# A change to a kernel

A Trainium2 kernel in Tile for eight cores. Each change is traced through the code before it is run; then its result is given, and at the end why.

## The reference

~~~python
import numpy as np
import jax
import jax.numpy as jnp
def _softmax(x, axis=-1):
    return jax.nn.softmax(x, axis=axis)
def _gelu(x):
    return jax.nn.gelu(x, approximate=True)
def _silu(x):
    return jax.nn.silu(x)
def _sigmoid(x):
    return jax.nn.sigmoid(x)
def _layernorm(x, axis=-1, eps=1e-05):
    m = jnp.mean(x, axis=axis, keepdims=True)
    v = jnp.var(x, axis=axis, keepdims=True)
    return (x - m) / jnp.sqrt(v + eps)
def _scatter_add(tgt, idx, src, axis=0):
    return tgt.at[idx].add(src)
def _segment_sum(src, seg, n):
    return jax.ops.segment_sum(src, seg, n)
kernel_name = 'mk_cond_seq_d1_seqx_r4_b30a02'
def setup_float32(seed: int=0):
    np.random.seed(seed)
    _w = jnp.asarray
    def _rec_inputs():
        import jax
        import jax.numpy as jnp
        _rk = jax.random.key(0)
        x = 7.22e-05 + 1 * jax.random.normal(jax.random.fold_in(_rk, 1), (2, 1024, 256), jnp.float32)
        _lenS = 1024 - jax.random.randint(jax.random.fold_in(_rk, 7), (2,), 0, max(1, 1024 // 4) + 1, jnp.int32)
        _lenS2 = 1024 - jax.random.randint(jax.random.fold_in(_rk, 8), (2,), 0, max(1, 1024 // 4) + 1, jnp.int32)
        cond_1024 = 0.0061147 + 1.02565 * jax.random.normal(jax.random.fold_in(_rk, 11), (2, 256), jnp.float32)
        return (x, cond_1024)
    x, cond_1024 = _rec_inputs()
    def _L0_cond_setup():
        import jax, jax.numpy as jnp
        import numpy as np
        DIM = 256
        MLP_RATIO = 4
        EPS = 1e-06
        def rmsnorm(x, w):
            return x * jax.lax.rsqrt(jnp.mean(x * x, axis=-1, keepdims=True) + EPS) * w
        def film(x, cond, w, b):
            ss = cond @ w + b
            scale, shift = jnp.split(ss, 2, axis=-1)
            return x * (1.0 + scale[:, None, :]) + shift[:, None, :]
        key = jax.random.key(0)
        ks = jax.random.split(key, 16)
        B, N, D = (4, 512, DIM)
        H = D * MLP_RATIO
        s = lambda fan_in: 1.0 / np.sqrt(fan_in)
        return {'x': jax.random.normal(ks[0], (B, N, D), jnp.float32), 'cond': jax.random.normal(ks[1], (B, D), jnp.float32), 'norm1_w': jnp.ones((D,), jnp.float32), 'film1_w': jax.random.normal(ks[2], (D, 2 * D), jnp.float32) * s(D), 'film1_b': jnp.zeros((2 * D,), jnp.float32), 'q_w': jax.random.normal(ks[3], (D, D), jnp.float32) * s(D), 'q_b': jnp.zeros((D,), jnp.float32), 'k_w': jax.random.normal(ks[4], (D, D), jnp.float32) * s(D), 'k_b': jnp.zeros((D,), jnp.float32), 'v_w': jax.random.normal(ks[5], (D, D), jnp.float32) * s(D), 'v_b': jnp.zeros((D,), jnp.float32), 'proj_w': jax.random.normal(ks[6], (D, D), jnp.float32) * s(D), 'proj_b': jnp.zeros((D,), jnp.float32), 'norm2_w': jnp.ones((D,), jnp.float32), 'film2_w': jax.random.normal(ks[7], (D, 2 * D), jnp.float32) * s(D), 'film2_b': jnp.zeros((2 * D,), jnp.float32), 'mlp_w1': jax.random.normal(ks[8], (D, H), jnp.float32) * s(D), 'mlp_b1': jnp.zeros((H,), jnp.float32), 'mlp_w2': jax.random.normal(ks[9], (H, D), jnp.float32) * s(H), 'mlp_b2': jnp.zeros((D,), jnp.float32)}
    _L0_cond_all = _L0_cond_setup()
    _L0_cond_in = {k: v for k, v in _L0_cond_all.items() if k in ('norm1_w', 'film1_w', 'film1_b', 'q_w', 'q_b', 'k_w', 'k_b', 'v_w', 'v_b', 'proj_w', 'proj_b', 'norm2_w', 'film2_w', 'film2_b', 'mlp_w1', 'mlp_b1', 'mlp_w2', 'mlp_b2')}
    del _L0_cond_all
    return {'x': x, 'cond_1024': cond_1024, 'L0_cond_norm1_w': _L0_cond_in['norm1_w'], 'L0_cond_film1_w': _L0_cond_in['film1_w'], 'L0_cond_film1_b': _L0_cond_in['film1_b'], 'L0_cond_q_w': _L0_cond_in['q_w'], 'L0_cond_q_b': _L0_cond_in['q_b'], 'L0_cond_k_w': _L0_cond_in['k_w'], 'L0_cond_k_b': _L0_cond_in['k_b'], 'L0_cond_v_w': _L0_cond_in['v_w'], 'L0_cond_v_b': _L0_cond_in['v_b'], 'L0_cond_proj_w': _L0_cond_in['proj_w'], 'L0_cond_proj_b': _L0_cond_in['proj_b'], 'L0_cond_norm2_w': _L0_cond_in['norm2_w'], 'L0_cond_film2_w': _L0_cond_in['film2_w'], 'L0_cond_film2_b': _L0_cond_in['film2_b'], 'L0_cond_mlp_w1': _L0_cond_in['mlp_w1'], 'L0_cond_mlp_b1': _L0_cond_in['mlp_b1'], 'L0_cond_mlp_w2': _L0_cond_in['mlp_w2'], 'L0_cond_mlp_b2': _L0_cond_in['mlp_b2']}
def reference_float32(x, cond_1024, L0_cond_norm1_w, L0_cond_film1_w, L0_cond_film1_b, L0_cond_q_w, L0_cond_q_b, L0_cond_k_w, L0_cond_k_b, L0_cond_v_w, L0_cond_v_b, L0_cond_proj_w, L0_cond_proj_b, L0_cond_norm2_w, L0_cond_film2_w, L0_cond_film2_b, L0_cond_mlp_w1, L0_cond_mlp_b1, L0_cond_mlp_w2, L0_cond_mlp_b2):
    import jax
    import jax.numpy as jnp
    def _L0_cond_ref(x, cond, norm1_w, film1_w, film1_b, q_w, q_b, k_w, k_b, v_w, v_b, proj_w, proj_b, norm2_w, film2_w, film2_b, mlp_w1, mlp_b1, mlp_w2, mlp_b2):
        import jax, jax.numpy as jnp
        import numpy as np
        DIM = 256
        MLP_RATIO = 4
        EPS = 1e-06
        def rmsnorm(x, w):
            return x * jax.lax.rsqrt(jnp.mean(x * x, axis=-1, keepdims=True) + EPS) * w
        def film(x, cond, w, b):
            ss = cond @ w + b
            scale, shift = jnp.split(ss, 2, axis=-1)
            return x * (1.0 + scale[:, None, :]) + shift[:, None, :]
        B, N, D = x.shape
        x_in = x
        h = film(rmsnorm(x, norm1_w), cond, film1_w, film1_b)
        Q = h @ q_w + q_b
        K = h @ k_w + k_b
        V = h @ v_w + v_b
        scores = jnp.einsum('bnd,bmd->bnm', Q, K) * D ** (-0.5)
        attn = jax.nn.softmax(scores, axis=-1)
        out = jnp.einsum('bnm,bmd->bnd', attn, V)
        x = x_in + (out @ proj_w + proj_b)
        x_in = x
        h = film(rmsnorm(x, norm2_w), cond, film2_w, film2_b)
        h = jax.nn.gelu(h @ mlp_w1 + mlp_b1, approximate=False) @ mlp_w2 + mlp_b2
        return x_in + h
    x = _L0_cond_ref(x, cond_1024, L0_cond_norm1_w, L0_cond_film1_w, L0_cond_film1_b, L0_cond_q_w, L0_cond_q_b, L0_cond_k_w, L0_cond_k_b, L0_cond_v_w, L0_cond_v_b, L0_cond_proj_w, L0_cond_proj_b, L0_cond_norm2_w, L0_cond_film2_w, L0_cond_film2_b, L0_cond_mlp_w1, L0_cond_mlp_b1, L0_cond_mlp_w2, L0_cond_mlp_b2)
    return x
_drawn_inputs = setup_float32
def setup_float32(seed=0):
    import zlib
    import numpy as np
    out = dict(_drawn_inputs(seed))
    spreads = {'L0_cond_norm1_w': (1.0, 0.2),
     'L0_cond_film1_b': (0.0, 0.1),
     'L0_cond_q_b': (0.0, 0.1),
     'L0_cond_k_b': (0.0, 0.1),
     'L0_cond_v_b': (0.0, 0.1),
     'L0_cond_proj_b': (0.0, 0.1),
     'L0_cond_norm2_w': (1.0, 0.2),
     'L0_cond_film2_b': (0.0, 0.1),
     'L0_cond_mlp_b1': (0.0, 0.1),
     'L0_cond_mlp_b2': (0.0, 0.1)}
    factors = {}
    for name, (base, spread) in spreads.items():
        noise = np.random.default_rng([zlib.crc32(name.encode()), seed]).standard_normal(out[name].shape)
        drawn = base * np.exp(spread * noise) if base else spread * noise
        out[name] = jnp.asarray(drawn.astype(out[name].dtype))
    for name, factor in factors.items():
        out[name] = (out[name] * factor).astype(out[name].dtype)
    return out
def setup_inputs():
    return {k: jnp.asarray(v).astype(jnp.bfloat16) for k, v in setup_float32(0).items()}
def reference(**inputs):
    out = reference_float32(**{k: v.astype(jnp.float32) for k, v in inputs.items()})
    return jax.tree.map(lambda v: v.astype(jnp.bfloat16), out)
~~~

## The kernel

This version passes the check below.

~~~python
from concourse import bass, mybir
from concourse.libnrt import (
    PhysicalAddress,
    get_dma_mask_from_physical,
    logical_to_physical_core_id,
)
from concourse.masks import make_identity
F32 = mybir.dt.float32
BF16 = mybir.dt.bfloat16
ACT = mybir.ActivationFunctionType
ALU = mybir.AluOpType
AX = mybir.AxisListType
ENG = mybir.EngineType
PRE = "L0_cond_"
def input_shard_spec():
    return {"x": ("core_a", None, None), "cond_1024": ("core_a", None)}
def kernel(tc, ins, outs):
    nc = tc.nc
    out = outs[0]
    x = ins["x"]
    w = {k[len(PRE):]: v for k, v in ins.items() if k.startswith(PRE)}
    cond = ins["cond_1024"]
    with (
        tc.sbuf_pool(name="const", bufs=1) as cp,
        tc.sbuf_pool(name="junk", bufs=6) as jp,
        tc.psum_pool(name="pss", bufs=3) as pss,
        tc.psum_pool(name="psu", bufs=2) as psu,
        tc.psum_pool(name="psm", bufs=3) as psm,
        tc.manual_schedule(),
    ):
        every = cp.tile([128, 2, 7, 256], BF16, name="every")
        groups = [list(range(8))]
        condr = cp.tile([2, 128], BF16, name="condr")
        vecA = cp.tile([6, 128], BF16, name="vecA")
        qbr = cp.tile([4, 128], BF16, name="qbr")
        vecB = cp.tile([14, 128], BF16, name="vecB")
        rowb = cp.tile([128, 2, 256], BF16, name="rowb")
        xr = cp.tile([128, 8, 256], BF16, name="xr")
        own = xr
        wt = {}
        for name, cols in (("q_w", 256), ("k_w", 256), ("v_w", 256), ("proj_w", 256),
                           ("film1_w", 512), ("film2_w", 512), ("mlp_w1", 1024)):
            wt[name] = cp.tile([128, 2, cols], BF16, name=name)
        w2 = cp.tile([128, 8, 256], BF16, name="w2")
        def rows(ap, n):
            return ap[:].rearrange("(r c) -> r c", r=n)
        def wload(eng, name):
            eng.dma_start(out=wt[name][:], in_=w[name][:, :].rearrange("(k p) c -> p k c", p=128))
        wload(nc.scalar, "q_w")
        wload(nc.scalar, "k_w")
        nc.scalar.dma_start(out=condr[:], in_=cond[0, :].rearrange("(r c) -> r c", r=2))
        def film1(eng, half):
            eng.dma_start(out=wt["film1_w"][:, :, half * 256:(half + 1) * 256],
                          in_=w["film1_w"][:, half * 256:(half + 1) * 256].rearrange("(k p) c -> p k c", p=128))
        film1(nc.scalar, 0)
        nc.scalar.preload_act_table_set("natural_log_exp_and_others")
        pid = nc.sync.partition_id()
        for c in range(4):
            nc.sync.dma_start(
                out=xr[:, 2 * c:2 * c + 2, :],
                in_=x[0, bass.ds(((pid + c) % 4) * 256, 256), :].rearrange("(p t) d -> p t d", t=2),
            )
            if c == 1:
                film1(nc.sync, 1)
        wload(nc.sync, "v_w")
        wload(nc.sync, "proj_w")
        wload(nc.sync, "film2_w")
        wload(nc.sync, "mlp_w1")
        nc.sync.dma_start(out=w2[:], in_=w["mlp_w2"][:, :].rearrange("(k p) c -> p k c", p=128))
        wz = cp.tile([128, 512], BF16, name="wz")
        nc.vector.memset(wz[:], 0.0)
        ident = cp.tile([128, 128], BF16, name="ident")
        make_identity(nc, ident[:])
        onec = cp.tile([128, 1], BF16, name="onec")
        nc.vector.memset(onec[:], 1.0)
        epsb = cp.tile([128, 1], F32, name="epsb")
        nc.vector.memset(epsb[:], 1e-6)
        nc.gpsimd.dma_start(out=vecA[2:6, :], in_=rows(w["film1_b"], 4))
        nc.gpsimd.dma_start(out=vecA[0:2, :], in_=rows(w["norm1_w"], 2))
        nc.gpsimd.dma_start(out=qbr[0:2, :], in_=rows(w["q_b"], 2))
        nc.gpsimd.dma_start(out=qbr[2:4, :], in_=rows(w["v_b"], 2))
        def filler(pool, tag):
            p = pool.tile([128, 512], F32, name="wp", tag=tag)
            def fill(n, cols=128):
                for _ in range(n):
                    nc.tensor.matmul(p[:, :cols], lhsT=wz[:, :128], rhs=wz[:, :cols], start=True, stop=True)
            return fill
        with tc.collective(replica_groups=groups, shared_outs=[every[:]], sems=8) as cc:
            nc.gpsimd.dma_start(out=vecB[0:2, :], in_=rows(w["norm2_w"], 2))
            nc.gpsimd.dma_start(out=vecB[2:6, :], in_=rows(w["film2_b"], 4))
            nc.gpsimd.dma_start(out=vecB[6:14, :], in_=rows(w["mlp_b1"], 8))
            nc.gpsimd.dma_start(out=rowb[:, 0, :], in_=w["proj_b"][:].partition_broadcast(128))
            nc.gpsimd.dma_start(out=rowb[:, 1, :], in_=w["mlp_b2"][:].partition_broadcast(128))
            mhalf = cp.tile([128, 1], F32, name="mhalf")
            nc.gpsimd.memset(mhalf[:], -0.5)
            def transpose(dst_ps, src):
                nc.tensor.transpose(dst_ps, src, ident[: src.shape[0], : src.shape[0]])
            def columns(src, n, name):
                p = psm.tile([128, n], BF16, name="colp", tag="m")
                transpose(p[:], src[:])
                c = cp.tile([128, n], F32, name=name)
                nc.vector.tensor_copy(c[:], p[:])
                return c
            def wT(name, engine, pool=psm, tag="m"):
                p = pool.tile([128, 2, 256], BF16, name="wtp", tag=tag)
                for k in range(2):
                    for j in range(2):
                        transpose(p[:, k, j * 128:(j + 1) * 128], wt[name][:, j, k * 128:(k + 1) * 128])
                t = cp.tile([128, 2, 256], BF16, name=name + "T")
                engine(t[:], p[:])
                return t
            def merge(l, r, p, d):
                for j in range(2):
                    nc.tensor.matmul(p, lhsT=l[:, j, d * 128:(d + 1) * 128], rhs=r[:, j, :],
                                     start=(j == 0), stop=(j == 1))
            def film_mm(fw, condc, fps=None, cols=range(4)):
                if fps is None:
                    fps = psm.tile([128, 4], F32, name="fps", tag="m")
                for c in cols:
                    for k in range(2):
                        nc.tensor.matmul(fps[:, c:c + 1], lhsT=fw[:, k, c * 128:(c + 1) * 128],
                                         rhs=condc[:, k:k + 1], start=(k == 0), stop=(k == 1))
                return fps
            def film(fps, bias, nw, tag):
                ss = cp.tile([128, 4], F32, name="fss" + tag)
                nc.vector.tensor_tensor(out=ss[:], in0=fps, in1=bias, op=ALU.add)
                a = cp.tile([128, 2], F32, name="a" + tag)
                nc.vector.scalar_tensor_tensor(out=a[:], in0=ss[:, 0:2], scalar=1.0, in1=nw,
                                               op0=ALU.add, op1=ALU.mult)
                return a, ss[:, 2:4]
            def matvec(lhs, rhs):
                p = psm.tile([128, 2], F32, name="cps", tag="m")
                for m in range(2):
                    for k in range(2):
                        nc.tensor.matmul(p[:, m:m + 1], lhsT=lhs[:, k, m * 128:(m + 1) * 128],
                                         rhs=rhs[:, k:k + 1], start=(k == 0), stop=(k == 1))
                return p
            def sumsq_dve(dst, src, start=0.0):
                j = jp.tile([128, 256], BF16, name="jd", tag="jd")
                nc.vector.tensor_tensor_reduce(out=j[:], in0=src, in1=src, scale=1.0, scalar=start,
                                               op0=ALU.mult, op1=ALU.add, accum_out=dst)
            def sumsq_act(dst, src):
                j = jp.tile([128, 256], BF16, name="ja", tag="ja")
                nc.scalar.activation(out=j[:], in_=src, func=ACT.Square, accum_out=dst)
            def ln_ms(dst, ss):
                nc.scalar.activation(out=dst, in_=ss, func=ACT.Ln, scale=1.0 / 256, bias=epsb[:])
            def rstd_act(dst, lnv, ss):
                ln_ms(lnv, ss)
                nc.scalar.activation(out=dst, in_=lnv, func=ACT.Exp, scale=-0.5)
            xT = cp.tile([128, 2, 8, 128], BF16, name="xT")
            xn = cp.tile([128, 8, 256], BF16, name="xn")
            ssq = cp.tile([128, 8], F32, name="ssq")
            lnv = cp.tile([128, 8], F32, name="lnv")
            rr = cp.tile([128, 8], F32, name="rr")
            def scale_dve(t):
                nc.vector.tensor_scalar(xn[:, t, :], xr[:, t, :], rr[:, t:t + 1], None, op0=ALU.mult)
            def scale_act(t):
                nc.scalar.activation(out=xn[:, t, :], in_=xr[:, t, :], func=ACT.Copy, scale=rr[:, t:t + 1])
            def rstd_keys(c):
                rstd_act(rr[:, 2 * c:2 * c + 2], lnv[:, 2 * c:2 * c + 2], ssq[:, 2 * c:2 * c + 2])
            def xtrans_mm(c):
                p = psm.tile([128, 2, 2, 128], BF16, name="xtp", tag="m")
                for t in range(2):
                    for d in range(2):
                        transpose(p[:, d, t, :], xn[:, 2 * c + t, d * 128:(d + 1) * 128])
                return p
            def xtrans(c, copy):
                p = xtrans_mm(c)
                copy(xT[:, :, 2 * c:2 * c + 2, :], p[:])
            fill = filler(psu, "u")
            fill(4, 512)
            fill(3)
            wqT = wT("q_w", nc.vector.tensor_copy)
            sumsq_act(ssq[:, 0:1], xr[:, 0, :])
            sumsq_dve(ssq[:, 1:2], xr[:, 1, :])
            rstd_keys(0)
            cps = psm.tile([128, 2], BF16, name="condp", tag="m")
            transpose(cps[:], condr[:])
            condc = cp.tile([128, 2], BF16, name="condc")
            nc.vector.tensor_copy(condc[:], cps[:])
            p_wkT = psm.tile([128, 2, 256], BF16, name="wtp", tag="m")
            for k in range(2):
                for j in range(2):
                    transpose(p_wkT[:, k, j * 128:(j + 1) * 128], wt["k_w"][:, j, k * 128:(k + 1) * 128])
            vcA = columns(vecA, 6, "vcA")
            wkT = cp.tile([128, 2, 256], BF16, name="k_wT")
            nc.vector.tensor_copy(wkT[:], p_wkT[:])
            fill(5)
            gp = [pss.tile([128, 256], F32, name="gps", tag="s") for d in range(2)]
            fps1 = film_mm(wt["film1_w"], condc, cols=(0, 1))
            merge(wqT, wkT, gp[0][:], 0)
            ssa = cp.tile([128, 2], F32, name="ssa")
            nc.vector.tensor_tensor(out=ssa[:], in0=fps1[:, 0:2], in1=vcA[:, 2:4], op=ALU.add)
            a1 = cp.tile([128, 2], F32, name="a1")
            nc.vector.scalar_tensor_tensor(out=a1[:], in0=ssa[:], scalar=1.0, in1=vcA[:, 0:2],
                                           op0=ALU.add, op1=ALU.mult)
            fps1s = psm.tile([128, 4], F32, name="fps", tag="m")
            film_mm(wt["film1_w"], condc, fps1s, (2, 3))
            merge(wqT, wkT, gp[1][:], 1)
            qbc_ps = psm.tile([128, 4], BF16, name="qbp", tag="m")
            transpose(qbc_ps[:], qbr[:])
            sumsq_act(ssq[:, 2:3], xr[:, 2, :])
            for t in range(2):
                scale_dve(t)
            G = cp.tile([128, 2, 256], BF16, name="G")
            nc.scalar.activation(out=G[:, 0, :], in_=gp[0][:], func=ACT.Copy, scale=a1[:, 0:1])
            s1 = cp.tile([128, 2], F32, name="s1")
            nc.vector.tensor_tensor(out=s1[:], in0=fps1s[:, 2:4], in1=vcA[:, 4:6], op=ALU.add)
            s1b = cp.tile([128, 2], BF16, name="s1b")
            nc.vector.tensor_copy(s1b[:], s1[:])
            qbc = cp.tile([128, 4], F32, name="qbc")
            nc.vector.tensor_copy(qbc[:], qbc_ps[:])
            nc.vector.tensor_scalar(G[:, 1, :], gp[1][:], a1[:, 1:2], None, op0=ALU.mult)
            sumsq_act(ssq[:, 3:4], xr[:, 3, :])
            rstd_keys(1)
            p_x0 = xtrans_mm(0)
            cqp = matvec(wt["q_w"], s1b)
            nc.vector.tensor_copy(xT[:, :, 0:2, :], p_x0[:])
            cq = cp.tile([128, 2], BF16, name="cq")
            nc.vector.tensor_tensor(out=cq[:], in0=cqp[:], in1=qbc[:, 0:2], op=ALU.add)
            a1s = cp.tile([128, 2], F32, name="a1s")
            nc.vector.tensor_scalar(a1s[:], a1[:], 1.0 / 16, None, op0=ALU.mult)
            fill(2)
            p_wvT = psu.tile([128, 2, 256], BF16, name="wtp", tag="u")
            for k in range(2):
                for j in range(2):
                    transpose(p_wvT[:, k, j * 128:(j + 1) * 128], wt["v_w"][:, j, k * 128:(k + 1) * 128])
            PT = cp.tile([128, 2, 256], BF16, name="PT")
            pps = []
            for e in range(2):
                p = pss.tile([128, 256], F32, name="ptp", tag="s")
                for d in range(2):
                    nc.tensor.matmul(p[:], lhsT=G[:, d, e * 128:(e + 1) * 128], rhs=xT[:, d, 0:2, :],
                                     start=(d == 0), stop=(d == 1))
                pps.append(p)
                if e == 0:
                    gk = matvec(wkT, cq)
            cvp = matvec(wt["v_w"], s1b)
            for t in (5, 7):
                sumsq_act(ssq[:, t:t + 1], xr[:, t, :])
            wvT = cp.tile([128, 2, 256], BF16, name="v_wT")
            nc.scalar.activation(out=wvT[:], in_=p_wvT[:], func=ACT.Copy)
            nc.gpsimd.tensor_scalar(xn[:, 3, :], xr[:, 3, :], rr[:, 3:4], None, op0=ALU.mult)
            scale_dve(2)
            sumsq_dve(ssq[:, 6:7], xr[:, 6, :])
            sumsq_dve(ssq[:, 4:5], xr[:, 4, :])
            gcol = cp.tile([128, 2], F32, name="gcol")
            nc.vector.tensor_tensor(out=gcol[:], in0=gk[:], in1=a1s[:], op=ALU.mult)
            cv = cp.tile([128, 2], F32, name="cv")
            nc.vector.tensor_tensor(out=cv[:], in0=cvp[:], in1=qbc[:, 2:4], op=ALU.add)
            cvb = cp.tile([128, 2, 128], BF16, name="cvb")
            nc.gpsimd.tensor_copy(cvb[:], cv[:].unsqueeze(2).to_broadcast([128, 2, 128]))
            nc.scalar.activation(out=PT[:, 0, :], in_=pps[0][:], func=ACT.Identity,
                                 scale=a1s[:, 0:1], bias=gcol[:, 0:1])
            nc.vector.tensor_scalar(PT[:, 1, :], pps[1][:], a1s[:, 1:2], gcol[:, 1:2],
                                    op0=ALU.mult, op1=ALU.add)
            xtrans(1, nc.vector.tensor_copy)
            small = psm.tile([128, 20], F32, name="small", tag="m")
            film_mm(wt["film2_w"], condc, small[:, 16:20])
            nc.tensor.matmul(small[:, 0:14], lhsT=vecB[:], rhs=ident[:14, :14], start=True, stop=True)
            wvpp = psu.tile([128, 2, 256], F32, name="wvpp", tag="u")
            for d in range(2):
                merge(wvT, wt["proj_w"], wvpp[:, d, :], d)
            cyp = psm.tile([128, 256], F32, name="cyp", tag="m")
            for k in range(2):
                nc.tensor.matmul(cyp[:], lhsT=cvb[:, k, :], rhs=wt["proj_w"][:, k, :], start=(k == 0), stop=(k == 1))
            rstd_act(rr[:, 4:8], lnv[:, 4:8], ssq[:, 4:8])
            xres = cp.tile([128, 2, 256], F32, name="xres")
            cyb = cp.tile([128, 256], F32, name="cyb")
            AT = cp.tile([128, 2, 8, 128], BF16, name="AT")
            def score_tile():
                return pss.tile([128, 4, 128], F32, name="sp", tag="s")
            def scores(p, t, h, js=range(4)):
                for j in js:
                    for e in range(2):
                        nc.tensor.matmul(p[:, j, :], lhsT=xT[:, e, 4 * h + j, :], rhs=PT[:, e, t * 128:(t + 1) * 128],
                                         start=(j == 0 and e == 0), stop=(e == 1), skip_group_check=True)
            def exps(p, t, h):
                nc.scalar.activation(out=AT[:, t, 4 * h:4 * h + 4, :], in_=p[:], func=ACT.Exp)
            ups = [None, None]
            def values(t, h, js=None):
                if h == 0:
                    ups[t] = psu.tile([128, 256], F32, name="ups", tag="u")
                p = ups[t]
                for j in js or range(4 * h, 4 * h + 4):
                    for e in range(2):
                        nc.tensor.matmul(p[:, e * 128:(e + 1) * 128], lhsT=xn[:, j, e * 128:(e + 1) * 128], rhs=AT[:, t, j, :],
                                         start=(j == 0 and e == 0), stop=(j == 7), skip_group_check=True)
            def row_sums(t):
                for j in range(8):
                    nc.tensor.matmul(lps[:, t:t + 1], lhsT=AT[:, t, j, :], rhs=onec[:],
                                     start=(t == 0 and j == 0), stop=(j == 7), skip_group_check=True)
            s00 = score_tile()
            scores(s00, 0, 0)
            scale_dve(4)
            scale_act(5)
            scale_dve(6)
            scale_dve(7)
            vcB = cp.tile([128, 20], F32, name="vcB")
            nc.vector.tensor_copy(vcB[:, 0:14], small[:, 0:14])
            nc.vector.tensor_copy(vcB[:, 16:20], small[:, 16:20])
            cyc = cp.tile([128, 256], F32, name="cyc")
            nc.scalar.activation(out=cyc[:], in_=cyp[:], func=ACT.Copy)
            exps(s00, 0, 0)
            nc.gpsimd.tensor_tensor(out=cyb[:], in0=cyc[:], in1=rowb[:, 0, :], op=ALU.add)
            for t in range(2):
                nc.gpsimd.tensor_tensor(out=xres[:, t, :], in0=own[:, t, :], in1=cyb[:], op=ALU.add)
            xtrans(2, nc.vector.tensor_copy)
            xtrans(3, nc.vector.tensor_copy)
            s10 = score_tile()
            scores(s10, 1, 0)
            exps(s10, 1, 0)
            s01 = score_tile()
            scores(s01, 0, 1)
            exps(s01, 0, 1)
            a2, s2 = film(vcB[:, 16:20], vcB[:, 2:6], vcB[:, 0:2], "2")
            a2r = cp.tile([128, 2], F32, name="a2r")
            nc.vector.tensor_scalar(a2r[:], a2[:], 16.0, None, op0=ALU.mult)
            wvp = cp.tile([128, 2, 256], BF16, name="wvp")
            for d in range(2):
                nc.vector.tensor_scalar(wvp[:, d, :], wvpp[:, d, :], a1[:, d:d + 1], None, op0=ALU.mult)
            values(0, 0)
            s11 = score_tile()
            scores(s11, 1, 1, range(2))
            values(0, 1)
            lps = psm.tile([128, 4], F32, name="lps", tag="m")
            row_sums(0)
            scores(s11, 1, 1, range(2, 4))
            UT = cp.tile([128, 2, 2, 128], BF16, name="UT")
            rL = cp.tile([128, 2], F32, name="rL")
            x1 = cp.tile([128, 2, 256], F32, name="x1")
            h2T = cp.tile([128, 2, 2, 128], BF16, name="h2T")
            ss2 = cp.tile([128, 2], F32, name="ss2")
            r2 = cp.tile([128, 2], F32, name="r2")
            x1b = cp.tile([128, 2, 256], BF16, name="x1b")
            diag = cp.tile([128, 2, 128], BF16, name="diag")
            g = cp.tile([128, 8, 2, 128], BF16, name="g")
            res = cp.tile([128, 2, 256], BF16, name="res")
            x1p = cp.tile([128, 2, 256], F32, name="x1p")
            def collect(t):
                nc.vector.tensor_copy(UT[:, t], ups[t][:].rearrange("p (a b) -> p a b", a=2))
            def project(t, p):
                for e in range(2):
                    nc.tensor.matmul(p[:, 0:256], lhsT=UT[:, t, e, :], rhs=wvp[:, e, :], start=(e == 0), stop=(e == 1))
            def add_residual(t, p):
                nc.vector.scalar_tensor_tensor(out=x1[:, t, :], in0=p[:, 0:256], scalar=rL[:, t:t + 1], in1=xres[:, t, :],
                                               op0=ALU.mult, op1=ALU.add)
            def residual(t, p):
                add_residual(t, p)
                sumsq_dve(ss2[:, t:t + 1], x1[:, t, :], 256e-6)
                nc.gpsimd.tensor_tensor(out=r2[:, t:t + 1], in0=ss2[:, t:t + 1], in1=mhalf[:], op=ALU.pow)
            def residual_out(t):
                nc.gpsimd.tensor_tensor(out=x1p[:, t, :], in0=x1[:, t, :], in1=rowb[:, 1, :], op=ALU.add)
            def norm2_copy(t):
                nc.vector.tensor_copy(x1b[:, t, :], x1[:, t, :])
            def norm2_diag(t):
                nc.vector.tensor_scalar(diag[:, t, :], ident[:], r2[:, t:t + 1], None, op0=ALU.mult)
            def norm2(t):
                ps = []
                for d in range(2):
                    p = psm.tile([128, 128], F32, name="x2p", tag="m")
                    nc.tensor.matmul(p[:], lhsT=x1b[:, t, d * 128:(d + 1) * 128], rhs=diag[:, t, :], start=True, stop=True)
                    ps.append(p)
                nc.vector.tensor_scalar(h2T[:, 0, t, :], ps[0][:], a2r[:, 0:1], s2[:, 0:1], op0=ALU.mult, op1=ALU.add)
                nc.scalar.activation(out=h2T[:, 1, t, :], in_=ps[1][:], func=ACT.Identity,
                                     scale=a2r[:, 1:2], bias=s2[:, 1:2])
            def up_bias(i):
                p = pss.tile([128, 4, 128], F32, name="m1p", tag="s")
                nc.scalar.activation(out=p[:], in_=vcB[:, 6 + 4 * i:10 + 4 * i].unsqueeze(2).to_broadcast([128, 4, 128]),
                                     func=ACT.Copy)
                return p
            def up(t, i, p):
                for j in range(4):
                    for d in range(2):
                        c = (i * 4 + j) * 128
                        nc.tensor.matmul(p[:, j, :], lhsT=wt["mlp_w1"][:, d, c:c + 128], rhs=h2T[:, d, t, :],
                                         start=False, stop=(d == 1), skip_group_check=True)
                nc.scalar.activation(out=g[:, 4 * i:4 * i + 4, t, :], in_=p[:], func=ACT.Gelu)
            def down(t, p, js, start, stop):
                for k, j in enumerate(js):
                    nc.tensor.matmul(p[:, 0:256], lhsT=g[:, j, t, :], rhs=w2[:, j, :],
                                     start=start and k == 0, stop=stop and k == len(js) - 1)
            def finish(t, p):
                nc.vector.tensor_tensor(out=res[:, t, :], in0=p[:, 0:256], in1=x1p[:, t, :], op=ALU.add)
            good = cp.tile([128, 2, 2], BF16, name="good")
            count = cp.tile([1, 1], mybir.dt.int32, name="count")
            def redo():
                nc.scalar.preload_act_table_set("natural_log_exp_and_others")
                A = cp.tile([128, 2, 8, 128], BF16, name="A")
                mx = cp.tile([128, 2, 8], F32, name="mx")
                ST = cp.tile([128, 8, 128], F32, name="ST")
                mrow = cp.tile([1, 8, 128], BF16, name="mrow")
                nm = cp.tile([128, 2], F32, name="nm")
                L2 = cp.tile([128, 2, 2], F32, name="L2")
                lnL = cp.tile([128, 2], F32, name="lnL")
                ln2 = cp.tile([128, 1], F32, name="ln2")
                sc = cp.tile([128, 256], F32, name="sc")
                eps256 = cp.tile([128, 1], F32, name="eps256")
                nc.gpsimd.memset(eps256[:], 256e-6)
                room = [psu.tile([128, 512], F32, name="room", tag="u") for h in range(2)]
                def copy(dst, src):
                    nc.scalar.activation(out=dst, in_=src, func=ACT.Copy)
                for t in range(2):
                    for h, p in enumerate(room):
                        p4 = p[:].rearrange("p (a b) -> p a b", a=4)
                        scores(p4, t, h)
                        copy(ST[:, 4 * h:4 * h + 4, :], p4)
                    nc.gpsimd.tensor_reduce(out=mrow[:], in_=ST[:], axis=AX.C, op=ALU.max)
                    for j in range(8):
                        nc.tensor.matmul(room[0][:, j:j + 1], lhsT=mrow[:, j, :], rhs=onec[0:1, :],
                                         start=(j == 0), stop=True, skip_group_check=True)
                    copy(mx[:, t, :], room[0][:, 0:8])
                    for j in range(1, 8):
                        nc.gpsimd.tensor_scalar(mx[:, t, 0:1], mx[:, t, 0:1], mx[:, t, j:j + 1], None, op0=ALU.max)
                    nc.gpsimd.tensor_scalar(nm[:, t:t + 1], mx[:, t, 0:1], -1.0, None, op0=ALU.mult)
                    for h, p in enumerate(room):
                        for e in range(2):
                            nc.tensor.matmul(p[:], lhsT=PT[:, e, t * 128:(t + 1) * 128],
                                             rhs=xT[:, e, 4 * h:4 * h + 4, :], start=(e == 0), stop=(e == 1))
                    for h, p in enumerate(room):
                        nc.scalar.activation(out=A[:, t, 4 * h:4 * h + 4, :], in_=p[:].rearrange("p (a b) -> p a b", a=4),
                                             func=ACT.Exp, bias=nm[:, t:t + 1], accum_out=L2[:, t, h:h + 1])
                    nc.scalar.activation(out=lnL[:, t:t + 1], in_=L2[:, t, 0:1], func=ACT.Ln, bias=L2[:, t, 1:2])
                    nc.scalar.activation(out=rL[:, t:t + 1], in_=lnL[:, t:t + 1], func=ACT.Exp, scale=-1.0)
                    for h, p in enumerate(room):
                        for j in range(4):
                            nc.tensor.matmul(p[:, j * 128:(j + 1) * 128], lhsT=A[:, t, 4 * h + j, :], rhs=ident[:],
                                             start=(j == 0), stop=True, skip_group_check=True)
                        copy(AT[:, t, 4 * h:4 * h + 4, :], p[:].rearrange("p (a b) -> p a b", a=4))
                    for j in range(8):
                        for e in range(2):
                            nc.tensor.matmul(room[0][:, e * 128:(e + 1) * 128], lhsT=xn[:, j, e * 128:(e + 1) * 128],
                                             rhs=AT[:, t, j, :], start=(j == 0 and e == 0), stop=(j == 7), skip_group_check=True)
                    copy(UT[:, t], room[0][:, 0:256].rearrange("p (a b) -> p a b", a=2))
                project(0, room[1])
                nc.scalar.activation(out=sc[:], in_=room[1][:, 0:256], func=ACT.Copy, scale=rL[:, 0:1])
                nc.gpsimd.tensor_tensor(out=x1[:, 0, :], in0=sc[:], in1=xres[:, 0, :], op=ALU.add)
                sumsq_act(ss2[:, 0:1], x1[:, 0, :])
                nc.scalar.activation(out=ln2[:], in_=ss2[:, 0:1], func=ACT.Ln, bias=eps256[:])
                nc.scalar.activation(out=r2[:, 0:1], in_=ln2[:], func=ACT.Exp, scale=-0.5)
                nc.scalar.preload_act_table_set("gelu_and_others")
                copy(x1b[:, 0, :], x1[:, 0, :])
                nc.scalar.activation(out=diag[:, 0, :], in_=ident[:], func=ACT.Copy, scale=r2[:, 0:1])
                for d, p in enumerate(room):
                    nc.tensor.matmul(p[:, 0:128], lhsT=x1b[:, 0, d * 128:(d + 1) * 128], rhs=diag[:, 0, :], start=True, stop=True)
                    nc.scalar.activation(out=h2T[:, d, 0, :], in_=p[:, 0:128], func=ACT.Identity,
                                         scale=a2r[:, d:d + 1], bias=s2[:, d:d + 1])
            def inverse(t):
                nc.vector.reciprocal(rL[:, t:t + 1], lps[:, t:t + 1])
            collect(0)
            inverse(0)
            y0 = psm.tile([128, 256], F32, name="yp", tag="m")
            project(0, y0)
            u00 = up_bias(0)
            u01 = up_bias(1)
            exps(s11, 1, 1)
            nc.scalar.preload_act_table_set("gelu_and_others")
            residual(0, y0)
            norm2_copy(0)
            values(1, 0)
            row_sums(1)
            nc.vector.tensor_scalar(good[:, 0, :], lps[:, 0:2], 1e25, None, op0=ALU.is_le)
            nc.vector.tensor_scalar(good[:, 1, :], lps[:, 0:2], 1e-25, None, op0=ALU.is_ge)
            inverse(1)
            values(1, 1, (4, 5, 6))
            for i in range(4):
                nc.tensor.matmul(lps[0:1, 2:3], lhsT=good[:, i // 2, i % 2:i % 2 + 1], rhs=onec[:],
                                 start=False, stop=(i == 3), skip_group_check=True)
            values(1, 1, (7,))
            fill = filler(psu, "u")
            fill(4)
            nc.vector.tensor_copy(count[:], lps[0:1, 2:3])
            norm2_diag(0)
            collect(1)
            norm2(0)
            fill(6)
            y1 = psm.tile([128, 256], F32, name="yp", tag="m")
            rows_good = nc.values_load(count[:1, :1], engines=[ENG.PE, ENG.Pool, ENG.Activation], min_val=0, max_val=512,
                                       skip_runtime_bounds_check_because="a count of ones")
            with tc.If(rows_good < 512, preferred_fallthrough_block=False):
                redo()
            project(1, y1)
            u11 = up_bias(1)
            up(0, 0, u00)
            up(0, 1, u01)
            residual(1, y1)
            norm2_copy(1)
            norm2_diag(1)
            residual_out(0)
            residual_out(1)
            u10 = up_bias(0)
            d0, d1 = (psu.tile([128, 512], F32, name="m2p", tag="u") for t in range(2))
            down(0, d0, range(4), True, False)
            norm2(1)
            down(0, d0, range(4, 8), False, True)
            finish(0, d0)
            up(1, 1, u11)
            up(1, 0, u10)
            down(1, d1, range(4, 8), True, False)
            down(1, d1, range(4), False, True)
            finish(1, d1)
            oflat = out[:, :, :].rearrange("b n d -> (b n) d").rearrange("(r p t) d -> p t r d", p=128, t=2)
            sets = (((1, 2), (3, 4, 5, 6), (7,)), ((1, 2), (3,), (4,), (5, 6), (7,)))
            first = (0, 3)
            for arm in tc.SwitchCoreId([ENG.Pool, ENG.SP, ENG.Activation], n=128):
                rank = arm.logical % 8
                if rank == 0:
                    cc.wait_entry_barrier(synchronizes=[every[:]])
                    def arrive(t, k):
                        inc = 0
                        for r in sets[t][k]:
                            src = logical_to_physical_core_id(arm.logical + r)
                            inc += get_dma_mask_from_physical(src, arm.pa.phys).bit_count()
                        cc.wait_inc(cc.sems[first[t] + k], inc, acquire=[every[:, t, sets[t][k][0] - 1:sets[t][k][-1]]])
                    def store(eng, t, k):
                        lo, hi = sets[t][k][0], sets[t][k][-1] + 1
                        eng.dma_start(out=oflat[:, t, lo:hi], in_=every[:, t, lo - 1:hi - 1])
                    for t in range(2):
                        for k in range(len(sets[t])):
                            arrive(t, k)
                    nc.sync.dma_start(out=oflat[:, 0, 0], in_=res[:, 0, :])
                    store(nc.sync, 0, 0)
                    store(nc.sync, 0, 1)
                    store(nc.scalar, 0, 2)
                    nc.scalar.dma_start(out=oflat[:, 1, 0], in_=res[:, 1, :])
                    store(nc.sync, 1, 0)
                    store(nc.scalar, 1, 2)
                    store(nc.sync, 1, 3)
                    store(nc.scalar, 1, 1)
                    store(nc.sync, 1, 4)
                else:
                    root = PhysicalAddress.from_phys(logical_to_physical_core_id(arm.logical - rank))
                    mask = get_dma_mask_from_physical(arm.pa.phys, root.phys)
                    for t in range(2):
                        k = [rank in ranks for ranks in sets[t]].index(True)
                        cc.remote_dma(every[:, t, rank - 1], res[:, t, :], remote_sem=cc.sems[first[t] + k], pid=root.pnc,
                                      routing_id=root.rid, dma_engine_mask=mask)
~~~

## The check

Each version is built for the chip and then run in the instruction-level simulator with its race detector on. The run must end, and the outputs must be finite and agree with the reference within bounds. A version can fail by a data race, a semaphore race, a deadlock, NaN or inf, wrong values, a read of memory that it has not written, or a refusal by the build. The simulator fills memory that was never written with NaN and refuses most reads of bytes that still belong to an earlier tile. Tile gives a tile its slot at its first write; tiles of one tag take their slots in the order in which the code first writes them, while other ready work may be reordered; a deadlock over slots is found when the kernel is built.

## Change 1, to the kernel above

~~~diff
--- before.py
+++ after.py
@@ -250,6 +250,7 @@
             nc.vector.tensor_tensor(out=cv[:], in0=cvp[:], in1=qbc[:, 2:4], op=ALU.add)
             cvb = cp.tile([128, 2, 128], BF16, name="cvb")
             nc.gpsimd.tensor_copy(cvb[:], cv[:].unsqueeze(2).to_broadcast([128, 2, 128]))
+            rstd_act(rr[:, 4:8], lnv[:, 4:8], ssq[:, 4:8])
             nc.scalar.activation(out=PT[:, 0, :], in_=pps[0][:], func=ACT.Identity,
                                  scale=a1s[:, 0:1], bias=gcol[:, 0:1])
             nc.vector.tensor_scalar(PT[:, 1, :], pps[1][:], a1s[:, 1:2], gcol[:, 1:2],
@@ -264,7 +265,6 @@
             cyp = psm.tile([128, 256], F32, name="cyp", tag="m")
             for k in range(2):
                 nc.tensor.matmul(cyp[:], lhsT=cvb[:, k, :], rhs=wt["proj_w"][:, k, :], start=(k == 0), stop=(k == 1))
-            rstd_act(rr[:, 4:8], lnv[:, 4:8], ssq[:, 4:8])
             xres = cp.tile([128, 2, 256], F32, name="xres")
             cyb = cp.tile([128, 256], F32, name="cyb")
             AT = cp.tile([128, 2, 8, 128], BF16, name="AT")
@@ -291,7 +291,7 @@
                     nc.tensor.matmul(lps[:, t:t + 1], lhsT=AT[:, t, j, :], rhs=onec[:],
                                      start=(t == 0 and j == 0), stop=(j == 7), skip_group_check=True)
             s00 = score_tile()
-            scores(s00, 0, 0)
+            scores(s00, 0, 0, range(2))
             scale_dve(4)
             scale_act(5)
             scale_dve(6)
@@ -301,11 +301,12 @@
             nc.vector.tensor_copy(vcB[:, 16:20], small[:, 16:20])
             cyc = cp.tile([128, 256], F32, name="cyc")
             nc.scalar.activation(out=cyc[:], in_=cyp[:], func=ACT.Copy)
-            exps(s00, 0, 0)
             nc.gpsimd.tensor_tensor(out=cyb[:], in0=cyc[:], in1=rowb[:, 0, :], op=ALU.add)
             for t in range(2):
                 nc.gpsimd.tensor_tensor(out=xres[:, t, :], in0=own[:, t, :], in1=cyb[:], op=ALU.add)
             xtrans(2, nc.vector.tensor_copy)
+            scores(s00, 0, 0, range(2, 4))
+            exps(s00, 0, 0)
             xtrans(3, nc.vector.tensor_copy)
             s10 = score_tile()
             scores(s10, 1, 0)
@@ -456,12 +457,12 @@
             exps(s11, 1, 1)
             nc.scalar.preload_act_table_set("gelu_and_others")
             residual(0, y0)
-            norm2_copy(0)
             values(1, 0)
             row_sums(1)
             nc.vector.tensor_scalar(good[:, 0, :], lps[:, 0:2], 1e25, None, op0=ALU.is_le)
             nc.vector.tensor_scalar(good[:, 1, :], lps[:, 0:2], 1e-25, None, op0=ALU.is_ge)
             inverse(1)
+            norm2_copy(0)
             values(1, 1, (4, 5, 6))
             for i in range(4):
                 nc.tensor.matmul(lps[0:1, 2:3], lhsT=good[:, i // 2, i % 2:i % 2 + 1], rhs=onec[:],
@@ -470,13 +471,13 @@
             fill = filler(psu, "u")
             fill(4)
             nc.vector.tensor_copy(count[:], lps[0:1, 2:3])
+            rows_good = nc.values_load(count[:1, :1], engines=[ENG.PE, ENG.Pool, ENG.Activation], min_val=0, max_val=512,
+                                       skip_runtime_bounds_check_because="a count of ones")
             norm2_diag(0)
             collect(1)
             norm2(0)
             fill(6)
             y1 = psm.tile([128, 256], F32, name="yp", tag="m")
-            rows_good = nc.values_load(count[:1, :1], engines=[ENG.PE, ENG.Pool, ENG.Activation], min_val=0, max_val=512,
-                                       skip_runtime_bounds_check_because="a count of ones")
             with tc.If(rows_good < 512, preferred_fallthrough_block=False):
                 redo()
             project(1, y1)
@@ -496,9 +497,16 @@
             finish(0, d0)
             up(1, 1, u11)
             up(1, 0, u10)
-            down(1, d1, range(4, 8), True, False)
-            down(1, d1, range(4), False, True)
-            finish(1, d1)
+            halves = [slice(0, 128), slice(128, 256)]
+            def down_half(c, js, start):
+                for k, j in enumerate(js):
+                    nc.tensor.matmul(d1[:, c], lhsT=g[:, j, 1, :], rhs=w2[:, j, c], start=start and k == 0,
+                                     stop=not start and k == len(js) - 1, skip_group_check=True)
+            for c in halves:
+                down_half(c, range(4, 8), True)
+            for c in halves:
+                down_half(c, range(4), False)
+                nc.vector.tensor_tensor(out=res[:, 1, c], in0=d1[:, c], in1=x1p[:, 1, c], op=ALU.add)
             oflat = out[:, :, :].rearrange("b n d -> (b n) d").rearrange("(r p t) d -> p t r d", p=128, t=2)
             sets = (((1, 2), (3, 4, 5, 6), (7,)), ((1, 2), (3,), (4,), (5, 6), (7,)))
             first = (0, 3)
~~~

### Trace

1. The diff, hunk by hunk.
- `rstd_act(rr[:, 4:8], ...)` moves above the `PT` writes; it touches `ssq`, `lnv`, `rr` columns 4 to 7 on ScalarE.
- Its old call is removed.
- `scores(s00, 0, 0)` becomes `range(2)`; it touches `s00` (pss tag "s", one bank) and `xT`.
- `scores(s00, 0, 0, range(2, 4))` and `exps(s00, 0, 0)` now follow `xtrans(2, ...)`.
- `norm2_copy(0)` moves below `inverse(1)`; it touches `x1b` on VectorE.
- `values_load(count...)` moves above `norm2_diag(0)`; it touches registers of PE, Pool and Activation.
- `down(1, d1, ...)` and `finish(1, d1)` become `down_half` over two 128-column halves of `d1` (psu tag "u", [128, 512] F32, one 2 KiB bank), with two adds into `res[:, 1, c]`.

2. `rstd_act`: are all four of `ssq[:, 4:8]` written first? `for t in (5, 7): sumsq_act(...)` writes columns 5 and 7, and `sumsq_dve(ssq[:, 6:7], ...)` and `sumsq_dve(ssq[:, 4:5], ...)` write 6 and 4. All stand above the new place. Could ScalarE now wait in a circle? Those VectorE sums stand behind `scale_dve(2)`, which needs `rr[:, 2:3]` from `rstd_keys(1)`, issued earlier on ScalarE. Nothing VectorE does before the sums needs `PT[:, 0, :]`. ScalarE only waits longer, and the loop is open.

3. `s00` split: does the second part keep the first part's sums? In `scores`, `start=(j == 0 and e == 0)`. The first call runs j=0 (e=0 starts and clears the bank's bits, e=1 adds) and j=1 (e=0 finds clear bits and overwrites, e=1 adds). The second call runs j=2 and j=3 with no start at all. Their columns 256 to 511 still have clear bits, so e=0 overwrites and e=1 adds. Between them `xtrans(2, ...)` transposes into a psm tile, another bank, so no start falls in the bank of `s00`. The operands `xT[:, e, 2, :]` and `xT[:, e, 3, :]` come from `xtrans(1, ...)`, earlier. `exps` follows both parts. This hunk gives the same scores.

4. Slots around it. The psm tag "m" has 3 slots: `xtp` of `xtrans(1)`, `small`, `cyp`, then `xtp` of `xtrans(2)` and `xtp` of `xtrans(3)`. The fourth takes the first one's slot after its VectorE copy; the fifth takes that of `small` after the two `vcB` copies, which precede it. Later `lps` needs the slot of `cyp`, freed by `cyc` on ScalarE, which precedes `exps(s00, 0, 0)`. The pss order `s00`, `s10`, `s01`, `s11` is unchanged: `s11` reuses the slot of `s00` after its `exps`, which precedes `s11` in the code. There is no cycle over slots.

5. `norm2_copy(0)`: its reader is `norm2(0)`, still later. VectorE now waits in `good` and `inverse(1)` for `row_sums(1)` first. PE needs `AT[:, 1, ...]` from `exps(s11, 1, 1)` for that, and ScalarE needs nothing from `x1b`. No engine waits on the copy before `norm2(0)`, so the move only delays it.

6. `values_load`: who writes `count` before it? `nc.vector.tensor_copy(count[:], lps[0:1, 2:3])` stands directly above. PE holds before `norm2(0)` until VectorE has copied; the copy depends on the four count matmuls, already issued on PE. Pool's `r2` power of `residual(0, y0)` is issued before the load, so `norm2_diag(0)` still gets `r2`. ScalarE's part of `norm2(0)` comes after its load. The `tc.If` remains after `norm2(0)`, so the order of `h2T` against `redo()` is kept.

7. `down_half`: first call, `c = slice(0, 128)`, js 4 to 7, `start=True`. k=0 (j=4) issues start=True: the bits of the whole 2 KiB bank over 128 partitions clear, columns 0 to 127 are overwritten, and their bits are set. j=5, 6, 7 add. Columns 0 to 127 now hold S0(4..7), bits set.

8. Second call, `c = slice(128, 256)`, js 4 to 7. k=0 again has `start=start and k == 0`, so start=True. Does it clear only its own 128 columns? The Trainium skill's PSUM page says that a first matmul clears the bits of the whole bank on the quadrants it writes, not merely the columns of its output, while leaving the data. Both halves lie in `d1[:, 0:256]`, bytes 0 to 1023 of one bank, with all 128 partitions. So the bits of columns 0 to 127 become clear while S0(4..7) stays as data. j=4 to 7 then leave S1(4..7) in columns 128 to 255, bits set.

9. Third call, `c = slice(0, 128)`, `range(4)`, `start=False`. At j=0 the bits of columns 0 to 127 are clear, so the matmul overwrites S0(4..7) and sets the bits. j=1, 2, 3 add. The half ends as S0(0..3). The fourth call on columns 128 to 255 finds its bits set and adds correctly to S1(0..7). `skip_group_check=True` is passed on every matmul, so by its name the group check is waived for this pattern; PSUM itself raises no error, as the same page states for one group clearing another's bits.

10. Size of the loss. `res[:, 1, 0:128]` receives `d1` without 512 of the 1024 hidden units of `mlp_w2`, for every odd token and the first 128 features. With weights of scale 1/sqrt(1024) and gelu values of order one, the missing term is a few tenths against outputs of order one, well beyond bfloat16 rounding. It is finite.

11. The add between the third and fourth calls: VectorE reads `d1[:, 0:128]` while PE next writes columns 128 to 255 of the same bank. Is that a bank conflict? Tile serializes two engines on one bank within a tensor, so PE waits. The operands of the add are one PSUM input and one SBUF input, which VectorE may take. Both halves of `res[:, 1, :]` are written before the stores and `remote_dma`, so no unwritten byte is sent.

12. Weighing: the moved reads, slots and waits all close, and no hunk stops the run. The second start in the bank of `d1` is certain on every schedule, since PE issues the four `down_half` calls in order and `start` is fixed by k. The forecast is a run that ends with finite but wrong values in the first 128 features of half the tokens.

Verdict before the run: it gives wrong values (chance of passing: 3 in 100).

### Result

The version gave wrong values.

~~~text
AssertionError: relative error 2.249680e-01 > 2e-2
assert 0.22496802110066422 < 0.02
~~~

## Trying a fix

Steps 8 and 9 found this fault: the second `down_half` call starts again in the bank of `d1`, so the third overwrites the sums of j=4 to 7 in columns 0 to 127. The relative error 2.249680e-01 against the bound 2e-2 is the missing half of that product. Only the first call may start.

~~~diff
--- before.py
+++ after.py
@@ -499,12 +499,12 @@
             up(1, 0, u10)
             halves = [slice(0, 128), slice(128, 256)]
-            def down_half(c, js, start):
+            def down_half(c, js, start, stop=False):
                 for k, j in enumerate(js):
                     nc.tensor.matmul(d1[:, c], lhsT=g[:, j, 1, :], rhs=w2[:, j, c], start=start and k == 0,
-                                     stop=not start and k == len(js) - 1, skip_group_check=True)
+                                     stop=stop and k == len(js) - 1, skip_group_check=True)
             for c in halves:
-                down_half(c, range(4, 8), True)
+                down_half(c, range(4, 8), c.start == 0)
             for c in halves:
-                down_half(c, range(4), False)
+                down_half(c, range(4), False, True)
                 nc.vector.tensor_tensor(out=res[:, 1, c], in0=d1[:, c], in1=x1p[:, 1, c], op=ALU.add)
             oflat = out[:, :, :].rearrange("b n d -> (b n) d").rearrange("(r p t) d -> p t r d", p=128, t=2)
~~~

The one start clears the bank's bits. The second call finds columns 128 to 255 clear, overwrites at j=4 and adds from j=5; calls three and four then add in both halves, giving all 8 products each. Stop now falls only at each half's end. No tile, slot or wait is added. The remaining risk is a fault elsewhere in the change that the wrong values hid, such as the moved `values_load`. Chance of passing: 93 in 100.

The patched version passed the check.

The pass confirms that with one start in the bank of `d1` the outputs come within the bound; the patched version was not run on a chip. The patch cures the fault and gives up nothing: both halves, the add between them and the moved lines stay, with no added order. The moved `rstd_act`, `scores`, `norm2_copy` and `values_load` passed only together, so none is proven alone.

## Why change 1 failed

The rule is the one that the Trainium skill's PSUM page gives: a first matmul clears the written-bits of the whole bank over the quadrants it writes, so of the groups open together there only the first matmul issued may carry a start. Before the change `down(1, d1, ...)` ran one group of 256 columns with a single start. By the measured behaviour on that page a chip would lose the same sums (not run).

The trace in hindsight. The forecast was right, by the true cause; steps 8 and 9 decided it. Recounted: 256 F32 columns are bytes 0 to 1023 of one bank; four blocks of 128 make 512 lost units; odd tokens only, since t=1. Step 10's size, "a few tenths against outputs of order one", was an estimate, not a computation; the measured error is of that order, though the message does not break it down. The patched version keeps the moved `rstd_act`, `scores`, `norm2_copy` and `values_load` and passes, so the check shows no fault in them together. It also keeps the add of step 11 between the third and fourth calls.

To carry over. When a matmul accumulation is split into column halves whose groups are open together, check whether both halves share a PSUM bank and quadrant: a second start there clears the first half's bits, so its next matmul overwrites instead of adding.
